# A change to a kernel

A Trainium2 kernel in raw Bass. Each change is traced through the code before it is run; then its result is given, and at the end why.

## The inputs

The reference program's inputs, by name, type and shape:

~~~text
L0_attn_x: float32 [8, 512, 128]
L0_attn_wq: float32 [128, 128]
L0_attn_bq: float32 [128]
L0_attn_wk: float32 [128, 128]
L0_attn_bk: float32 [128]
L0_attn_wv: float32 [128, 128]
L0_attn_bv: float32 [128]
L0_attn_wc: float32 [128, 128]
L0_attn_bc: float32 [128]
L0_ffn_router_w: float32 [8, 128]
L0_ffn_router_b: float32 [8]
L0_ffn_experts_inter: float32 [7, 128, 512]
L0_ffn_experts_out: float32 [7, 512, 128]
L1_attn_Wq: float32 [128, 128]
L1_attn_bq: float32 [128]
L1_attn_Wk: float32 [128, 128]
L1_attn_bk: float32 [128]
L1_attn_Wv: float32 [128, 128]
L1_attn_bv: float32 [128]
L1_attn_Wo: float32 [128, 128]
L1_attn_bo: float32 [128]
L1_ffn_signatures_raw: float32 [64, 128]
L1_ffn_knot_values: float32 [8]
L1_ffn_temperature: float32 [1]
L1_ffn_compress_w1: float32 [128, 32]
L1_ffn_compress_b1: float32 [32]
L1_ffn_compress_w2: float32 [32, 2]
L1_ffn_compress_b2: float32 [2]
L1_ffn_spline_w1: float32 [64, 2, 16]
L1_ffn_spline_b1: float32 [64, 16]
L1_ffn_spline_w2: float32 [64, 16, 1]
L1_ffn_spline_b2: float32 [64, 1]
L1_ffn_directions: float32 [64, 128]
L1_ffn_norm_gamma: float32 [128]
L1_ffn_norm_beta: float32 [128]
L1_ffn_output_scale: float32 [1]
L2_attn_Wq: float32 [128, 1024]
L2_attn_Wk: float32 [128, 1024]
L2_attn_Wv: float32 [128, 1024]
L2_attn_Wo: float32 [1024, 128]
L2_attn_bo: float32 [128]
L2_ffn_W: float32 [32, 128, 128]
L2_ffn_b: float32 [32, 128]
L2_ffn_ids: int32 [8]
L2_ffn_weights: float32 [8]
L3_attn_Wq: float32 [128, 128]
L3_attn_bq: float32 [128]
L3_attn_Wk: float32 [128, 128]
L3_attn_bk: float32 [128]
L3_attn_Wv: float32 [128, 128]
L3_attn_bv: float32 [128]
L3_ffn_gate_w: float32 [8, 128]
L3_ffn_w_up: float32 [8, 128, 512]
L3_ffn_w_down: float32 [8, 512, 128]
~~~

## The kernel

This version passes the check below. Parts that the changes do not touch are left out, as marked.

~~~python
from collections import namedtuple
from contextlib import ExitStack
import numpy as np
import concourse.bass as bass
import concourse.mybir as mybir
F32 = mybir.dt.float32
BF16 = mybir.dt.bfloat16
I32 = mybir.dt.int32
ALU = mybir.AluOpType
ACT = mybir.ActivationFunctionType
AX = mybir.AxisListType
P = 128
D = 128
B, L = 8, 512
TB = L // P
NT = B * TB
BT = 4
NB = 4
WT = NB * TB
EPS = 1e-5
KINDS = 8
class Chain:
# ... lines 23 to 28 left out
    def free(self, ins):
        ins.then_inc(self.sem, 1)
        self.n += 1
# ... lines 32 to 45 left out
class Norm:
    def __init__(self, nc, ctx, G, s, tag, psum=None, n=1, own_xb=True):
        sb = lambda name, shape, dt=F32: ctx.enter_context(nc.sbuf_tensor(f"{tag}_{name}", shape, dt))
        self.nc, self.G, self.s = nc, G, s
        self.n, self.tiles = n, n * TB
        self.xb = sb("xb", [P, self.tiles, D]) if own_xb else None
        self.stats = sb("stats", [P, self.tiles, 6])
        self.mv = sb("mv", [P, self.tiles, 2])
        self.ve = sb("ve", [P, self.tiles])
        self.rstd = sb("rstd", [P, self.tiles])
        self.xn = sb("xn", [P, self.tiles, D])
        self.xnT = sb("xnT", [P, n * L])
        self.psum = psum if psum is not None else [
            ctx.enter_context(nc.psum_tensor(f"{tag}_psT{i}", [P, L], F32))[:] for i in range(min(n, 2))]
# ... lines 60 to 62 left out
    def normalise(self, dve, do, src, dst):
        for k in range(self.n + 1):
            if k < self.n:
                self.tile_statistics(dve, do, src, k)
                self.aggregate(dve, do, k)
            if k:
                self.scale(dve, k, src, dst, k - 1)
    def tile_statistics(self, dve, do, src, k=0):
        for t in range(k * TB, k * TB + TB):
            do.free(dve.bn_stats(self.stats[:, t, :], src[:, t, :]))
    def aggregate(self, dve, do, k=0):
# ... lines 74 to 79 left out
    def scale(self, dve, turn, src, dst, k=0):
# ... lines 81 to 84 left out
    def gpsimd(self, pool, turn=1):
# ... lines 86 to 106 left out
    G = Shared()
    G.x, G.minus_half = sb("x", [P, NT + TB, D]), sb("minus_half", [P, TB])
    G.ident, G.ident16 = sb("ident", [P, P]), sb("ident16", [P, P], BF16)
    G.WcT, G.bcomb = sb("WcT", [D, D]), sb("bcomb", [P, D])
    G.M, G.gateT = sb("M", [D, KINDS, D]), sb("gateT", [D, KINDS])
    G.route = sb("route", [D, KINDS + NCT + COMP_H])
    G.table = sb("table", [NCT, T_ALL])
    G.knots, G.inv_temp, G.out_scale = sb("knots", [P, KINDS]), sb("inv_temp", [P, 1]), sb("out_scale", [P, 1])
    G.cb1, G.cw2, G.cb2 = sb("cb1", [P, COMP_H]), sb("cw2", [P, 2, COMP_H]), sb("cb2", [P, 2])
    G.half_gamma, G.half_beta, G.desc = sb("half_gamma", [P, D]), sb("half_beta", [P, D]), sb("desc", [P, KINDS])
# ... lines 117 to 180 left out
def adapters_prepare(nc, own, G, inp):
    K = inp["L2_ffn_ids"].shape[0]
    so = lambda n, shape, dt=F32: own.enter_context(nc.sbuf_tensor(n, shape, dt))
# ... lines 184 to 199 left out
        do = Chain(dve, s.sum_chain)
# ... lines 201 to 210 left out
    def turn(pe):
# ... lines 212 to 214 left out
def adapters_ffn(nc, G, tag):
    with ExitStack() as ctx:
        s = semaphores(nc, NORM_SEMS + "y_ready y_used")
        N = Norm(nc, ctx, G, s, tag, n=NB)
        y = [ctx.enter_context(nc.psum_tensor(f"{tag}_ps_y{i}", [P, TB, D], F32)) for i in range(2)]
        t1 = ctx.enter_context(nc.sbuf_tensor(tag + "_t", [P, WT, D], F32))
# ... lines 221 to 268 left out
def linear_experts_prepare(nc, own, G, inp):
    up, down = inp["L3_ffn_w_upT"], inp["L3_ffn_w_down"]
    E, I = up.shape[0], up.shape[1]
# ... lines 272 to 295 left out
    G.before = ctx.enter_context(nc.sbuf_tensor("before", [P, KINDS, KINDS], F32))
# ... lines 297 to 305 left out
def linear_experts_ffn(nc, G, tag):
    E = KINDS
    NY = 3
    with ExitStack() as ctx:
# ... lines 310 to 313 left out
        N = Norm(nc, ctx, G, s, tag, [psT[:]], n=NB)
        y = [ctx.enter_context(nc.psum_tensor(f"{tag}_y{i}", [P, 2, 4, D], F32)) for i in range(NY)]
        logits, probs, mask = sb("logits", [P, WT, E]), sb("probs", [P, WT, E]), sb("mask", [P, WT, E])
# ... lines 317 to 387 left out
    G.routerT, G.router_b = sb("routerT", [D, KINDS]), sb("router_b", [P, KINDS])
    G.upto, G.ones = sb("upto", [P, P]), sb("ones", [P, P])
    G.batch_no = sb("batch_no", [P, NT])
# ... lines 391 to 403 left out
def capacity_experts_ffn(nc, G, inp, tag):
    E = KINDS - 1
    I = inp["L0_ffn_experts_inter"].shape[2]
    C = I // P
    CAP = -(-B * L // KINDS)
    with ExitStack() as ctx:
# ... lines 410 to 415 left out
        with ExitStack() as own:
            s = semaphores(nc, NORM_SEMS + "logits_psum shifted exp_ready")
            N = Norm(nc, own, G, s, tag, n=NB)
            so = lambda n, shape, dt=F32: own.enter_context(nc.sbuf_tensor(f"{tag}_{n}", shape, dt))
            ps_l = own.enter_context(nc.psum_tensor(tag + "_ps_l", [P, 512], F32))
            logits, probs = so("logits", [P, WT, KINDS]), so("probs", [P, WT, KINDS])
# ... lines 422 to 472 left out
        with ExitStack() as own:
            so = lambda n, shape, dt=F32: own.enter_context(nc.sbuf_tensor(f"{tag}_{n}", shape, dt))
# ... lines 475 to 532 left out
        with ExitStack() as own:
            so = lambda n, shape, dt=F32: own.enter_context(nc.sbuf_tensor(f"{tag}_{n}", shape, dt))
# ... lines 535 to 594 left out
SB = 2
def segment_attention_prepare(nc, ctx, G, inp):
    sb = lambda n, shape, dt=F32: ctx.enter_context(nc.sbuf_tensor(n, shape, dt))
    G.seg_w = {n: sb(f"seg_{n}", [D, D]) for n in ("wq", "wk", "wv", "wc")}
    G.seg_bq, G.seg_bk = sb("seg_bq", [D, 1]), sb("seg_bk", [D, 1])
    G.seg_bv, G.seg_bc = sb("seg_bv", [P, D]), sb("seg_bc", [P, D])
    G.seg_P = sb("seg_P", [P, SB, TB, P])
# ... lines 602 to 613 left out
def segment_attention(nc, G, tag):
# ... lines 615 to 618 left out
    with ExitStack() as ctx:
# ... lines 620 to 624 left out
        N = Norm(nc, ctx, G, s, tag, [x[:] for x in k_ps], n=SB)
# ... lines 626 to 631 left out
        fT, t1 = sb("fT", [D, SB, L]), sb("t1", [P, SB, TB, D])
# ... lines 633 to 767 left out
def spline_prepare(nc, own, G, inp):
# ... lines 769 to 784 left out
    def load(dma):
        for to, of in loads:
            dma.dma_start(to, of).then_inc(s.sp_loaded, 16)
# ... lines 788 to 792 left out
        do = Chain(dve, s.sp_chain)
# ... lines 794 to 813 left out
def spline_ffn(nc, G, tag):
    NR = KINDS + NCT + COMP_H
    with ExitStack() as ctx:
# ... lines 817 to 820 left out
        with ExitStack() as own:
# ... lines 822 to 824 left out
            with nc.Fori(0, B // NB) as b:
                tiles = bass.ds(b * WT, WT)
                with nc.Block() as block:
                    @block.vector
                    def _(dve):
                        do = Chain(dve, s.v_chain)
                        N.vector(dve, do, b)
                        dve.wait_ge(s.xn_ready, WT)
# ... lines 833 to 856 left out
        with ExitStack() as own:
            so = lambda n, shape, dt=F32: own.enter_context(nc.sbuf_tensor(f"{tag}_{n}", shape, dt))
            s = semaphores(nc, "v_chain to_exp exp_ready pre_gelu gelu_ready pre_tanh tanh_ready")
# ... lines 860 to 864 left out
            with nc.Block() as block:
                @block.vector
                def _(dve):
                    do = Chain(dve, s.v_chain)
                    knot = lambda k: G.knots[:, k:k + 1].unsqueeze(2).to_broadcast(SH)
                    def calibrate(turn):
                        dve.tensor_scalar(sc[:], sc[:], G.inv_temp[:, 0:1], None, ALU.mult).then_inc(s.to_exp, 1)
                        dve.wait_ge(s.exp_ready, turn)
# ... lines 873 to 912 left out
                    dve.wait_ge(s.v_chain, do.n)
# ... lines 914 to 928 left out
        with ExitStack() as own:
            so = lambda n, shape, dt=F32: own.enter_context(nc.sbuf_tensor(f"{tag}_{n}", shape, dt))
# ... lines 931 to 937 left out
            with nc.Fori(0, B // NB) as b:
                tiles = bass.ds(b * WT, WT)
                with nc.Block() as block:
# ... lines 941 to 970 left out
                    def _(dve):
# ... lines 972 to 975 left out
                        dve.wait_ge(s.v_chain, do.n)
# ... lines 977 to 990 left out
                        dve.wait_ge(s.v_chain, do.n)
                        N.normalise(dve, do, y, xnb)
                        dve.wait_ge(s.xn_ready, WT)
# ... lines 994 to 999 left out
H, W8 = 16, 8
LANE = 64
SHIFT = 6 * W8
PRODUCTS = (("h", "h"), ("h", "m"), ("m", "h"), ("h", "l"), ("l", "h"), ("m", "m"))
def narrow_prepare(nc, ctx, G, inp, k):
# ... lines 1005 to 1007 left out
    G.nw = sb("w", [D, 3 * D])
    G.nb = sb("b", [P, 3 * D])
# ... lines 1010 to 1012 left out
        G.nwo, G.nbo = sb("wo", [D, D]), sb("bo", [P, D])
        G.rope = sb("rope", [P, 2, TB, W8 // 2])
        loads += [(G.nwo[:], inp[R + "Wo"]), (G.nbo[:], row_layout(inp[R + "bo"])), (G.rope[:], inp["rope"])]
    G.lanes = [sb(f"lanes{i}", [P, TB, 2 * H, LANE], BF16) for i in range(2)]
    G.v_pad = [sb(f"v_pad{i}", [P, TB, H, 32]) for i in range(2)]
    with ExitStack() as own:
        s = semaphores(nc, "nw_loaded lanes_cleared lanes_set")
        with nc.Block() as block:
            @block.sync
            def _(sp):
                for to, of in loads:
                    sp.dma_start(to, of).then_inc(s.nw_loaded, 16)
# ... lines 1025 to 1033 left out
            def _(dve):
                do = Chain(dve, s.lanes_set)
                do.free(dve.memset(G.lanes[0][:], 0.0))
                do(dve.memset(G.lanes[1][:], 0.0))
                for i in range(2):
                    do(dve.memset(G.lanes[i][:, :, H:, SHIFT:SHIFT + 3], 1.0))
# ... lines 1040 to 1043 left out
def narrow_attention(nc, G, k, tag):
    once = k == 1
    QH = 4
    LAG = 2
    PB = H // 2
    PAIRS = B * PB
    PU = 2 * TB
    UNITS = PAIRS * PU
# ... lines 1052 to 1057 stand in the diff
        s = semaphores(nc, "v_chain p_chain var_ready rstd_ready xn_ready xnT_psum xnT_ready "
                       "qkv_psum qkv_added rotated shift_cleared hi_ready lanes_ready hi_copied v_ready lanesT_psum "
                       "lanesT_ready score_psum max_ready shift_ready shiftedT_psum shiftedT_ready keys_psum "
                       "probs_ready pv_done sums_ready sumsT_psum out_ready first_ready inverse_ready normal_ready rest_ready "
                       "aoT_psum aoT_ready proj_psum x_added")
# ... lines 1063 to 1067 left out
        N = Norm(nc, ctx, G, s, tag, [ot_flat], own_xb=False)
        qkv = sb("qkv", [P, TB, 3 * H, W8])
# ... lines 1070 to 1073 left out
        if once:
            shiftedT = sb("shiftedT", [P, 2, L], BF16)
            ra, rb, rc = (sb(n, [P, TB, 2 * H, 4]) for n in ("ra", "rb", "rc"))
            sr, t1 = sb("sr", [P, TB, 2]), sb("t1", [P, TB, D])
# ... lines 1078 to 1080 left out
        qk = qkv[:, :, 0:2 * H, :]
        slot = lambda buf, i: G.lanes[buf][:, :, :, i * W8:(i + 1) * W8]
        q_slot = lambda buf, i: G.lanes[buf][:, :, 0:H, i * W8:(i + 1) * W8]
        k_slot = lambda buf, i: G.lanes[buf][:, :, H:, i * W8:(i + 1) * W8]
        of = lambda part, which: [i for i, pr in enumerate(PRODUCTS) if pr[which] == part]
        HI, MID = 0, 5
        x_of = lambda j: G.x[:, j * TB:(j + 1) * TB, :]
# ... lines 1088 to 1090 left out
        with nc.Block() as block:
            @block.tensor
            def _(pe):
                def norm_T(j):
                    pe.wait_ge(s.xn_ready, TB * (j + 1))
                    if j >= 2:
                        pe.wait_ge(s.out_ready, 4 * j - 5)
                    elif j:
                        pe.wait_ge(s.qkv_added, TB * j)
                    for t in range(TB):
                        last = pe.transpose(ot_ps[:, t, :], N.xn[:, t, :], G.ident[:])
                    last.then_inc(s.xnT_psum, 1)
                def qkv_product(j, t):
                    pe.wait_ge(s.xnT_ready, j + 1)
                    if t:
                        pe.wait_ge(s.qkv_added, TB * j + t)
                    pe.matmul(ot_flat[:, 0:3 * D], N.xnT[:, t * P:(t + 1) * P], G.nw[:], start=True, stop=True
                              ).then_inc(s.qkv_psum, 1)
# ... lines 1109 to 1116 stand in the diff
                        pe.wait_ge(s.hi_copied, j + 1)
                        if once and j:
                            pe.wait_ge(s.shift_cleared, j)
                    for w in range(2):
                        heads = slice(H * w + 2 * pair, H * w + 2 * pair + 2)
                        for t in range(TB):
                            last = pe.transpose(tr_ps[:, w, t * P:(t + 1) * P],
                                                G.lanes[j % 2][:, t, heads, :].rearrange("p h c -> p (h c)"),
                                                G.ident16[:])
# ... lines 1126 to 1132 stand in the diff
                    for t in range(TB):
                        last = pe.transpose(tr_ps[:, 0, t * P:(t + 1) * P],
                                            G.lanes[j % 2][:, t, 2 * pair:2 * pair + 2, :].rearrange("p h c -> p (h c)"),
                                            G.ident16[:])
                    last.then_inc(s.shiftedT_psum, 1)
# ... lines 1138 to 1141 left out
                def bank_free(n):
                    if n >= NA:
                        pe.wait_ge(s.max_ready if once else s.first_ready, n - NA + 1)
                def scores(g, t):
                    pe.wait_ge(s.lanesT_ready, g + 1)
# ... lines 1147 to 1150 left out
                def by_keys_and_score(p, i, a):
                    n = PU * p + 2 * i + a
                    pe.wait_ge(s.shiftedT_ready, p + 1)
                    if n >= 2:
                        pe.wait_ge(s.probs_ready, n - 1)
                    if p + LAG < PAIRS:
                        pe.wait_ge(s.lanesT_ready, p + LAG + 1)
                        bank_free(n + LAG * PU)
                    pe.matmul(st[a][:], lanesT[rows_of(a), p % NL, 1, i * P:(i + 1) * P],
                              shiftedT[rows_of(a), p % 2, :], start=True, stop=True).then_inc(s.keys_psum, 1)
                    if p + LAG < PAIRS:
                        score(n + LAG * PU)
                def by_keys(p, i, a):
                    n = PU * p + 2 * i + a
                    if n >= 2:
                        pe.wait_ge(s.probs_ready, n - 1)
                    pe.wait_ge(s.normal_ready, NORMS_BY_DVE * (p + 1))
                    pe.wait_ge(s.rest_ready, p + 1)
                    for t in range(TB):
                        last = pe.transpose(st[a][:, t * P:(t + 1) * P], first[:, p % NF, 2 * t + a, i * P:(i + 1) * P],
                                            G.ident[:])
                    last.then_inc(s.keys_psum, 1)
                def products(m):
                    q, kt = divmod(m, TB)
                    j = 2 * q // PB
                    if q * 2 % PB == 0 and kt == 0:
                        pe.wait_ge(s.v_ready, j + 1)
                    pe.wait_ge(s.probs_ready, PU * (2 * q + 1) + 2 * kt + 2)
                    if q and kt == 0:
                        pe.wait_ge(s.sums_ready, q)
                    for c in range(QH):
                        g = 2 * q + c // 2
                        last = pe.matmul(o_ps[32 * c:32 * c + 32, :], G.v_pad[j % 2][:, kt, 2 * g % H + c % 2, :],
                                         pT[:, (PU * g + 2 * kt + c % 2) % NP, :], start=(kt == 0), stop=(kt == TB - 1))
                    last.then_inc(s.pv_done, 1)
                def sums_T(q):
                    pe.wait_ge(s.sums_ready, q + 1)
                    if q:
                        pe.wait_ge(s.out_ready, q)
                    j, r = divmod(q, QH)
                    if r == QH - 1 and j + 2 < B + 1:
                        pe.wait_ge(s.qkv_added, TB * min(B, j + 2))
                    if once and r == 0 and j:
                        pe.wait_ge(s.x_added, j)
                    for t in range(TB):
                        last = pe.transpose(ot_ps[:, t, :], oT[:, t * P:(t + 1) * P], G.ident[:])
                    last.then_inc(s.sumsT_psum, 1)
                def heads_T(j):
                    pe.wait_ge(s.out_ready, QH * (j + 1))
                    for t in range(TB):
                        last = pe.transpose(ot_ps[:, t, :], ao[:, t].rearrange("p h w -> p (h w)"), G.ident[:])
                    last.then_inc(s.aoT_psum, 1)
                def output(j):
                    pe.wait_ge(s.aoT_ready, j + 1)
                    for t in range(TB):
                        last = pe.matmul(ot_ps[:, t, :], aoT[:, t * P:(t + 1) * P], G.nwo[:], start=True, stop=True)
                    last.then_inc(s.proj_psum, 1)
                norm_T(0)
                for t in range(TB):
                    qkv_product(0, t)
                for g in range(LAG):
                    lanes_T(g)
                    for t in range(TB):
                        scores(g, t)
                if once:
                    shifted_T(0)
                lanes_T(LAG)
# ... lines 1218 to 1251 stand in the diff
                if once:
                    heads_T(B - 1)
                    output(B - 1)
# ... lines 1255 to 1298 stand in the diff
                                      ).then_inc(s.max_ready, 1)
                def copy_lanes(g):
                    dve.wait_ge(s.lanesT_psum, g + 1)
                    if g >= NL:
                        dve.wait_ge(s.score_psum, PU * (g - NL + 1))
                    dve.tensor_copy(lanesT[:, g % NL], tr_ps[:]).then_inc(s.lanesT_ready, 1)
# ... lines 1305 to 1309 left out
                def normalise_first(g, u):
                    n = g % NR * PU + u
                    f = first[:, g % NF, u, :]
                    dve.tensor_scalar(f, f, rec1[:, n:n + 1], None, ALU.mult).then_inc(s.normal_ready, 1)
                def divide(q):
                    dve.wait_ge(s.sumsT_psum, q + 1)
                    if once and q and q % QH == 0:
                        dve.wait_ge(s.aoT_psum, q // QH)
                    o4 = ot_ps[:].rearrange("p t (j c) -> p t j c", c=32)
                    at = q % QH * QH
                    do(dve.reciprocal(rs[:], o4[:, :, :, W8]))
# ... lines 1321 to 1352 stand in the diff
                    for u in range(NORMS_BY_DVE):
# ... lines 1354 to 1393 stand in the diff
                def rotate(j, part):
                    x1, x2 = qkv[:, :, 0:2 * H, 0:4], qkv[:, :, 0:2 * H, 4:8]
                    cos, sin = (G.rope[:, i].unsqueeze(2).to_broadcast([P, TB, 2 * H, 4]) for i in range(2))
                    if part == 0:
                        pool.wait_ge(s.qkv_added, TB * (j + 1))
                        do.free(pool.tensor_tensor(ra[:], x1, cos, ALU.mult))
                        do.free(pool.tensor_tensor(rb[:], x2, sin, ALU.mult))
                        do(pool.tensor_tensor(rc[:], x1, sin, ALU.mult))
                    else:
                        do(pool.tensor_tensor(x2, x2, cos, ALU.mult))
                        do.free(pool.tensor_tensor(x2, rc[:], x2, ALU.add))
                        do(pool.tensor_tensor(x1, ra[:], rb[:], ALU.subtract))
                        pool.engine_nop().then_inc(s.rotated, 1)
                def clear_shift(j):
                    if j >= 2:
                        pool.wait_ge(s.shiftedT_psum, PB * (j - 1))
                    do(pool.memset(G.lanes[j % 2][:, :, 0:H, SHIFT:SHIFT + 3], 0.0))
                    pool.engine_nop().then_inc(s.shift_cleared, 1)
                def copy_v(j):
                    pool.wait_ge(s.qkv_added, TB * (j + 1))
                    if j >= 2:
                        pool.wait_ge(s.pv_done, TB * QH * (j - 1))
                    do(pool.tensor_copy(G.v_pad[j % 2][:, :, :, 0:W8], qkv[:, :, 2 * H:, :]))
                    pool.engine_nop().then_inc(s.v_ready, 1)
                def copy_high(j, which):
                    pool.wait_ge(s.hi_ready, j + 1)
# ... lines 1420 to 1422 left out
                    if which:
                        pool.engine_nop().then_inc(s.hi_copied, 1)
                def shift(g):
# ... lines 1426 to 1429 left out
                    pool.wait_ge(s.lanesT_psum, g + 1)
# ... lines 1431 to 1434 left out
                    pool.engine_nop().then_inc(s.shift_ready, 1)
                def normalise_rest(g):
# ... lines 1437 to 1440 left out
                    pool.engine_nop().then_inc(s.rest_ready, 1)
                N.gpsimd(pool, 1)
                pool.wait_ge(s.rstd_ready, 1)
                pool.wait_ge(s.xn_ready, TB)
# ... lines 1445 to 1456 left out
                for p in range(PAIRS):
                    j, r = divmod(p, PB)
                    if p + 1 < PAIRS:
                        if once:
# ... lines 1461 to 1463 left out
                    if j + 1 < B:
                        if once and r == 0:
                            clear_shift(j + 1)
                        if once and r in (1, 2):
                            rotate(j + 1, r - 1)
                        if r == 3:
                            copy_high(j + 1, 0)
# ... lines 1471 to 1477 stand in the diff
            def _(act):
                def copy_xnT(j):
                    act.wait_ge(s.xnT_psum, j + 1)
# ... lines 1481 to 1483 left out
                def copy_lanes(g):
                    act.wait_ge(s.lanesT_psum, g + 1)
                    if g >= NL:
                        act.wait_ge(s.keys_psum, PU * (g - NL + 1))
                        act.wait_ge(s.score_psum, PU * (g - NL + 1))
                    act.activation(lanesT[:, g % NL], tr_ps[:], ACT.Copy).then_inc(s.lanesT_ready, 1)
                def copy_shifted(g):
                    act.wait_ge(s.shiftedT_psum, g + 1)
                    if g >= 2:
                        act.wait_ge(s.keys_psum, PU * (g - 1))
                    act.activation(shiftedT[:, g % 2, :], tr_ps[:, 0, :], ACT.Copy).then_inc(s.shiftedT_ready, 1)
                def first_exp(n):
                    act.wait_ge(s.max_ready, n + 1)
                    g = n // PU
                    if g >= NF:
                        act.wait_ge(s.keys_psum, PU * (g - NF + 1))
                    act.activation(first[:, g % NF, n % PU, :], sa[n % NA][:], ACT.Exp, bias=neg_max[:, n:n + 1],
                                   accum_out=sum1[:, n % (NR * PU):n % (NR * PU) + 1]).then_inc(s.first_ready, 1)
                def probs(n):
                    act.wait_ge(s.keys_psum, n + 1)
                    g, kt = n // PU, n % PU // 2
                    if n >= NP:
                        act.wait_ge(s.pv_done, TB * ((g - NP // PU) // 2) + kt + 1)
                    act.activation(pT[:, n % NP, :], st[n % 2][:], ACT.Exp).then_inc(s.probs_ready, 1)
                def copy_sums(q):
                    act.wait_ge(s.pv_done, TB * (q + 1))
                    if q:
                        act.wait_ge(s.sumsT_psum, q)
                    act.activation(oT[:], o_ps[:], ACT.Copy).then_inc(s.sums_ready, 1)
# ... lines 1513 to 1518 left out
                if once:
                    copy_lanes(0)
                    copy_lanes(1)
                    copy_shifted(0)
                    copy_lanes(2)
                else:
                    for n in range(LAG * PU):
# ... lines 1526 to 1547 stand in the diff
                    copy_heads(B - 1)
        clear(nc, s)
WH = 64
NS = 2
def wide_prepare(nc, ctx, G, inp):
    sb = lambda n, shape, dt=F32: ctx.enter_context(nc.sbuf_tensor(f"w_{n}", shape, dt))
    I = H * WH
    G.ww = {n: sb(n, [D, I]) for n in ("Wq", "Wk", "Wv")}
    G.wwo, G.wbo = sb("wo", [P, I // P, D]), sb("bo", [P, D])
    G.alibi = sb("alibi", [P, H, L])
    slopes = (np.float32(1.0) / np.float32((2.0 ** 8) ** (1.0 / H)) ** np.arange(1, H + 1, dtype=np.float32))
    with ExitStack() as own:
        s = semaphores(nc, "ww_loaded distance_ready alibi_ready")
        distance = own.enter_context(nc.sbuf_tensor("w_distance", [P, L], F32))
        with nc.Block() as block:
# ... lines 1563 to 1577 left out
            def _(dve):
# ... lines 1579 to 1582 left out
                dve.wait_ge(s.alibi_ready, H)
        clear(nc, s)
def wide_attention(nc, G, tag):
    SCALE = float(WH) ** -0.5
    LAG = 2
    PB = H // 2
    PAIRS = BT * PB
    PU = 2 * TB
    UNITS = PAIRS * PU
    NF, NP = 3, 8
    with ExitStack() as ctx:
        sb = lambda n, shape, dt=F32: ctx.enter_context(nc.sbuf_tensor(f"{tag}_{n}", shape, dt))
        pb = lambda n, shape, dt=F32: ctx.enter_context(nc.psum_tensor(f"{tag}_ps_{n}", shape, dt))
        s = semaphores(nc, "v_chain p_chain var_ready rstd_ready xn_ready xnT_psum xnT_ready v_psum v_copied q_psum "
# ... lines 1597 to 1602 left out
        N = Norm(nc, ctx, G, s, tag, [misc[:]])
# ... lines 1604 to 1609 left out
        pairT, outT, t1 = sb("pairT", [P, 2, L]), sb("outT", [D, L]), sb("t1", [P, TB, D])
        def copy_xnT(act, j, buf):
            act.wait_ge(s.xnT_psum, j + 1)
            if j:
                act.wait_ge(s.k_psum, PB * j)
                act.wait_ge(s.v_psum, 2 * TB * j)
            act.activation(xnT[buf][:], misc[:], ACT.Copy).then_inc(s.xnT_ready, 1)
# ... lines 1617 to 1620 left out
        def copy_v(dve, n, buf):
            dve.wait_ge(s.v_psum, n + 1)
            if n >= 2 * TB:
                dve.wait_ge(s.pv_done, PU * PB * (n // (2 * TB)))
            t, half = n % (2 * TB) // 2, n % 2
            dve.tensor_copy(vw[buf][:, t, half * 512:(half + 1) * 512], misc[:]).then_inc(s.v_copied, 1)
# ... lines 1627 to 1651 left out
        with nc.Fori(0, B // BT) as b:
            tiles_of = lambda j: bass.ds(b * (BT * TB) + j * TB, TB)
            width = lambda t: (t + 1) * P
            with nc.Block() as block:
                @block.tensor
                def _(pe):
                    def project_q(g):
# ... lines 1659 to 1662 left out
                        if g >= LAG + 2:
                            if r == 1 and jp:
                                pe.wait_ge(s.x_added, jp)
# ... lines 1666 to 1689 left out
                    def by_keys(g, kt):
                        if kt == 0:
                            pe.wait_ge(s.normal_ready, PU * (g + 1))
                        for a in range(2):
                            n = PU * g + 2 * kt + a
                            if n >= 2:
                                pe.wait_ge(s.probs_ready, n - 1)
                            for t in range(kt, TB):
                                last = pe.transpose(st[a][:, t * P:(t + 1) * P], e[:, g % NF, 2 * t + a, kt * P:(kt + 1) * P],
                                                    G.ident[:])
                            last.then_inc(s.keys_psum, 1)
                    def products(g, kt):
                        j, pair = divmod(g, PB)
                        pe.wait_ge(s.probs_ready, PU * g + 2 * kt + 2)
                        if g >= 2 and kt == 0:
                            pe.wait_ge(s.pair_ready, g - 1)
                        if j and pair == 0 and kt == 0:
                            pe.wait_ge(s.v_copied, 2 * TB * j)
                        on = slice(kt * P, L)
                        for a in range(2):
                            c = (2 * pair + a) * WH
                            pe.matmul(o_ps[g % 2][a * WH:(a + 1) * WH, on], vw[j % 2][:, kt, c:c + WH],
                                      pT[:, (PU * g + 2 * kt + a) % NP, on],
                                      start=(kt == 0), stop=(kt == TB - 1)).then_inc(s.pv_done, 1)
                    def output(g):
                        pe.wait_ge(s.pair_ready, g + 1)
                        j, pair = divmod(g, PB)
                        if j and pair == 0:
                            pe.wait_ge(s.out_ready, j)
                        pe.matmul(acc_ps[:], G.wwo[:, pair, :], pairT[:, g % 2, :], start=(pair == 0),
                                  stop=(pair == PB - 1)).then_inc(s.acc_done, 1)
                    def out_T(j):
                        pe.wait_ge(s.out_ready, j + 1)
                        if j + 1 < BT:
                            pe.wait_ge(s.k_ready, PB * (j + 1) + LAG + 3)
# ... lines 1725 to 1729 left out
                    def norm_T(j):
                        pe.wait_ge(s.xn_ready, TB * (j + 1))
                        pe.wait_ge(s.k_ready, PB * j + 3 + LAG + 2)
                        for t in range(TB):
                            last = pe.transpose(misc[:, t * P:(t + 1) * P], N.xn[:, t, :], G.ident[:])
                        last.then_inc(s.xnT_psum, 1)
# ... lines 1736 to 1741 left out
                    for g in range(PAIRS):
                        j, r = divmod(g, PB)
                        for i in range(TB):
# ... lines 1745 to 1761 left out
                            if i >= 2 and r >= 4:
                                v = 2 * TB * j + 2 * (r - 4) + i - 2
                                if i == 2:
                                    pe.wait_ge(s.xnT_ready, j + 1)
                                    pe.wait_ge(s.k_ready, min(PAIRS, g + LAG + 2))
# ... lines 1767 to 1773 left out
                def _(dve):
# ... lines 1775 to 1800 left out
                    def add_to_x(j):
                        x = G.x[:, tiles_of(j), :]
                        do(dve.tensor_tensor(t1[:], x, G.wbo[:].unsqueeze(1).to_broadcast([P, TB, D]), ALU.add))
                        dve.wait_ge(s.outT_psum, j + 1)
                        dve.tensor_tensor(x, misc[:].rearrange("p (t d) -> p t d", d=D), t1[:], ALU.add
                                          ).then_inc(s.x_added, 1)
                        dve.wait_ge(s.x_added, j + 1)
# ... lines 1808 to 1845 left out
                def _(act):
# ... lines 1847 to 1871 left out
                    def copy_out(j):
                        act.wait_ge(s.acc_done, PB * (j + 1))
# ... lines 1874 to 1902 left out
        G = setup(nc, ctx, inp)
# ... lines 1904 to 1951 left out
~~~

## The check

Each version is built for the chip and then run in the instruction-level simulator with its race detector on. The run must end, and the outputs must be finite and agree with the reference within bounds. A version can fail by a data race, a semaphore race, a deadlock, NaN or inf, wrong values, a read of memory that it has not written, or a refusal by the build. The simulator fills memory that was never written with NaN and refuses most reads of bytes that still belong to an earlier tile. The race detector takes semaphore waits and drains, with what follows from them, as order. Queue order serves between TensorE's matmuls and transposes, except in the row-tile case below; on another engine it does not order a compute instruction's write after an earlier compute instruction's read, whatever the distance. It also counts as data races, when nothing orders them, two engines on one PSUM bank and 32-partition quadrant, reads included; two matmuls from different row tiles of one tiling mode into one bank and quadrant; and two Pool instructions in which different Q7 cores both read or both write the same 16 partitions, the cores being counted from each operand's start partition. A wait on an engine's compute instruction covers its earlier compute instructions. Most reads of SBUF or PSUM bytes last written under another tensor's name are refused, padding included.

## Change 1, to the kernel above

~~~diff
--- before.py
+++ after.py
@@ -1052,6 +1052,8 @@
     QUADS = PAIRS // 2
     NA, NL, NF, NP, NR = 3, 4, 3, 24, 4
     NORMS_BY_DVE = 6
+    QKV_AT = ((0, 3), (0, 6), (1, 2), (1, 3))
+    QKV_ADDED_AT = ((0, 4), (0, 7), (1, 2), (1, 4))
     with ExitStack() as ctx:
         sb = lambda n, shape, dt=F32: ctx.enter_context(nc.sbuf_tensor(f"{tag}_{n}", shape, dt))
         pb = lambda n, shape, dt=F32: ctx.enter_context(nc.psum_tensor(f"{tag}_ps_{n}", shape, dt))
@@ -1109,8 +1111,8 @@
                 def lanes_T(g):
                     if g:
                         pe.wait_ge(s.lanesT_ready, g)
-                    if once and g >= 2:
-                        pe.wait_ge(s.shiftedT_ready, g - 1)
+                    if once and g >= LAG:
+                        pe.wait_ge(s.shiftedT_ready, g - LAG + 1 if g == LAG else g - LAG)
                     j, pair = divmod(g, PB)
                     if pair == 0:
                         pe.wait_ge(s.lanes_ready, j + 1)
@@ -1126,7 +1128,7 @@
                     last.then_inc(s.lanesT_psum, 1)
                 def shifted_T(g):
                     pe.wait_ge(s.shift_ready, g + 1)
-                    pe.wait_ge(s.lanesT_ready, min(PAIRS, g + 2))
+                    pe.wait_ge(s.lanesT_ready, min(PAIRS, g + LAG + 1) if g else LAG)
                     if g:
                         pe.wait_ge(s.shiftedT_ready, g)
                     j, pair = divmod(g, PB)
@@ -1218,34 +1220,36 @@
                 for p in range(PAIRS):
                     j, r = divmod(p, PB)
                     more = j + 1 < B
-                    for i in range(TB):
+                    for slot_no in range(PU):
+                        i, a = divmod(slot_no, 2)
+                        at = (r, slot_no)
                         if once:
-                            by_keys_and_score(p, i, 0)
-                            by_keys_and_score(p, i, 1)
+                            by_keys_and_score(p, i, a)
                         else:
-                            by_keys(p, i, 0)
-                            if p + LAG < PAIRS:
+                            if a and p + LAG < PAIRS:
                                 scores(p + LAG, i)
-                            by_keys(p, i, 1)
-                        m = 2 * p + i // 2 - 3
-                        if i % 2 == 0 and m >= 0:
-                            products(m)
-                        if i == 0 and r == 0 and more:
-                            norm_T(j + 1)
-                        if i and r == 0 and more:
-                            qkv_product(j + 1, i - 1)
-                        if i == 0 and r == 1 and more:
-                            qkv_product(j + 1, TB - 1)
-                        if i == 1 and once and p + 1 < PAIRS:
+                            by_keys(p, i, a)
+                        if slot_no in (0, 4):
+                            m = 2 * p + slot_no // 4 - 3
+                            if m >= 0:
+                                products(m)
+                        if slot_no == (1 if once else 5) and p + LAG + 1 < PAIRS:
+                            lanes_T(p + LAG + 1)
+                        if once and slot_no == 5 and p + 1 < PAIRS:
                             shifted_T(p + 1)
-                        if i == 2 and p + LAG + 1 < PAIRS:
-                            lanes_T(p + LAG + 1)
-                        if i == 2 and p % 2 and p >= 3:
+                        if slot_no == 6 and p % 2 and p >= 3:
                             sums_T((p - 3) // 2)
-                        if once and r == 2 and j and i == 0:
-                            heads_T(j - 1)
-                        if once and r == 2 and j and i == 2:
-                            output(j - 1)
+                        if more:
+                            if at == (0, 2):
+                                norm_T(j + 1)
+                            for t, turn in enumerate(QKV_AT):
+                                if at == turn:
+                                    qkv_product(j + 1, t)
+                        if once and j:
+                            if at == (2, 2):
+                                heads_T(j - 1)
+                            if at == (2, 6):
+                                output(j - 1)
                 for m in range(2 * PAIRS - 3, 2 * PAIRS):
                     products(m)
                 sums_T(QUADS - 1)
@@ -1255,44 +1259,47 @@
             @block.vector
             def _(dve):
                 do = Chain(dve, s.v_chain)
-                def statistics(j):
-                    for t in range(TB):
-                        do.free(dve.bn_stats(N.stats[:, t, :], G.x[:, j * TB + t, :]))
-                def normalise(j):
-                    if j:
+                def statistics(j, t):
+                    do.free(dve.bn_stats(N.stats[:, t, :], G.x[:, j * TB + t, :]))
+                def normalise(j, t):
+                    if j and t == 0:
                         dve.wait_ge(s.xnT_psum, j)
                     dve.wait_ge(s.rstd_ready, j + 1)
-                    for t in range(TB):
-                        dve.tensor_scalar(N.xn[:, t, :], G.x[:, j * TB + t, :], N.mv[:, t, 0:1], N.rstd[:, t:t + 1],
-                                          ALU.subtract, ALU.mult).then_inc(s.xn_ready, 1)
+                    dve.tensor_scalar(N.xn[:, t, :], G.x[:, j * TB + t, :], N.mv[:, t, 0:1], N.rstd[:, t:t + 1],
+                                      ALU.subtract, ALU.mult).then_inc(s.xn_ready, 1)
                 def add_bias(j, t):
                     dve.wait_ge(s.qkv_psum, TB * j + t + 1)
                     if j and t == 0:
                         dve.wait_ge(s.v_ready, j)
                     dve.tensor_tensor(qkv[:, t].rearrange("p h w -> p (h w)"), ot_flat[:, 0:3 * D], G.nb[:], ALU.add
                                       ).then_inc(s.qkv_added, 1)
-                def split_high(j):
+                def split(j, step):
                     buf = j % 2
-                    if once:
-                        dve.wait_ge(s.rotated, j + 1)
+                    dve.wait_ge(s.v_chain, do.n)
+                    if step == 0:
+                        if once:
+                            dve.wait_ge(s.rotated, j + 1)
+                        else:
+                            dve.wait_ge(s.qkv_added, TB * (j + 1))
+                        if j >= 2:
+                            dve.wait_ge(s.lanesT_psum, PB * (j - 1))
+                            dve.wait_ge(s.hi_copied, j - 1)
+                            if once:
+                                dve.wait_ge(s.shiftedT_psum, PB * (j - 1))
+                        dve.tensor_copy(slot(buf, HI), qk).then_inc(s.hi_ready, 1)
+                    elif step == 1:
+                        dve.wait_ge(s.hi_ready, j + 1)
+                        do.free(dve.tensor_tensor(qk, qk, slot(buf, HI), ALU.subtract))
+                    elif step == 2:
+                        do.free(dve.tensor_copy(slot(buf, MID), qk))
+                    elif step == 3:
+                        do.free(dve.tensor_tensor(q_slot(buf, of("l", 0)[0]), qkv[:, :, 0:H, :], q_slot(buf, MID), ALU.subtract))
+                    elif step == 4:
+                        do.free(dve.tensor_tensor(k_slot(buf, of("l", 1)[0]), qkv[:, :, H:2 * H, :], k_slot(buf, MID), ALU.subtract))
                     else:
-                        dve.wait_ge(s.qkv_added, TB * (j + 1))
-                    if j >= 2:
-                        dve.wait_ge(s.lanesT_psum, PB * (j - 1))
-                        dve.wait_ge(s.hi_copied, j - 1)
-                        if once:
-                            dve.wait_ge(s.shiftedT_psum, PB * (j - 1))
-                    dve.tensor_copy(slot(buf, HI), qk).then_inc(s.hi_ready, 1)
-                    dve.wait_ge(s.hi_ready, j + 1)
-                    do(dve.tensor_tensor(qk, qk, slot(buf, HI), ALU.subtract))
-                def split_low(j):
-                    buf = j % 2
-                    do(dve.tensor_copy(slot(buf, MID), qk))
-                    do.free(dve.tensor_tensor(q_slot(buf, of("l", 0)[0]), qkv[:, :, 0:H, :], q_slot(buf, MID), ALU.subtract))
-                    do.free(dve.tensor_tensor(k_slot(buf, of("l", 1)[0]), qkv[:, :, H:2 * H, :], k_slot(buf, MID), ALU.subtract))
-                    do.free(dve.tensor_copy(q_slot(buf, of("m", 0)[0]), q_slot(buf, MID)))
-                    do(dve.tensor_copy(k_slot(buf, of("m", 1)[0]), k_slot(buf, MID)))
-                    dve.engine_nop().then_inc(s.lanes_ready, 1)
+                        do.free(dve.tensor_copy(q_slot(buf, of("m", 0)[0]), q_slot(buf, MID)))
+                        do(dve.tensor_copy(k_slot(buf, of("m", 1)[0]), k_slot(buf, MID)))
+                        dve.engine_nop().then_inc(s.lanes_ready, 1)
                 def maximum(n):
                     dve.wait_ge(s.score_psum, n + 1)
                     dve.tensor_reduce(neg_max[:, column(n):column(n) + 1], sa[n % NA][:], AX.X, ALU.max, negate=True
@@ -1321,32 +1328,38 @@
                     dve.tensor_tensor(ao[:, :, at:at + QH, :], o4[:, :, :, 0:W8],
                                       rs[:].unsqueeze(3).to_broadcast([P, TB, QH, W8]), ALU.mult
                                       ).then_inc(s.out_ready, 1)
-                def add_to_x(j):
-                    dve.wait_ge(s.out_ready, QH * (j + 1))
-                    if once:
-                        do(dve.tensor_tensor(t1[:], x_of(j), G.nbo[:].unsqueeze(1).to_broadcast([P, TB, D]), ALU.add))
+                def add_to_x(j, step):
+                    if once and step == 0:
+                        do.free(dve.tensor_tensor(t1[:], x_of(j), G.nbo[:].unsqueeze(1).to_broadcast([P, TB, D]), ALU.add))
+                    elif once:
+                        dve.wait_ge(s.v_chain, do.n)
                         dve.wait_ge(s.proj_psum, j + 1)
                         dve.tensor_tensor(x_of(j), ot_ps[:], t1[:], ALU.add).then_inc(s.x_added, 1)
-                    else:
+                    elif step == 1:
+                        dve.wait_ge(s.out_ready, QH * (j + 1))
                         dve.tensor_tensor(x_of(j), x_of(j), ao[:].rearrange("p t h w -> p t (h w)"), ALU.add
                                           ).then_inc(s.x_added, 1)
-                    dve.wait_ge(s.x_added, j + 1)
-                statistics(0)
+                        dve.wait_ge(s.x_added, j + 1)
+                for t in range(TB):
+                    statistics(0, t)
                 N.aggregate(dve, do)
-                statistics(1)
-                normalise(0)
+                for t in range(TB):
+                    statistics(1, t)
+                for t in range(TB):
+                    normalise(0, t)
                 dve.wait_ge(s.xn_ready, TB)
                 N.aggregate(dve, do)
                 for t in range(TB):
                     add_bias(0, t)
-                split_high(0)
-                split_low(0)
+                for step in range(6):
+                    split(0, step)
                 for g in range(LAG):
                     if not once:
                         copy_lanes(g)
                     for n in range(PU * g, PU * (g + 1)):
                         maximum(n)
-                normalise(1)
+                for t in range(TB):
+                    normalise(1, t)
                 if not once:
                     copy_lanes(LAG)
                     invert_sums(0)
@@ -1354,40 +1367,41 @@
                         normalise_first(0, u)
                 for p in range(PAIRS):
                     j, r = divmod(p, PB)
-                    more = j + 1 < B
-                    for i in range(TB):
-                        if i >= 2 and r == 0 and more:
-                            add_bias(j + 1, i - 2)
-                        if i < 2 and r == 1 and more:
-                            add_bias(j + 1, i + 2)
+                    for slot_no in range(PU):
+                        at = (r, slot_no)
                         if p + LAG < PAIRS:
-                            maximum(PU * (p + LAG) + 2 * i)
-                            maximum(PU * (p + LAG) + 2 * i + 1)
+                            maximum(PU * (p + LAG) + slot_no)
                         if not once and p + 1 < PAIRS:
-                            if i == 0:
+                            if slot_no == 0:
                                 invert_sums(p + 1)
-                            for u in (2 * i, 2 * i + 1):
-                                if u < NORMS_BY_DVE:
-                                    normalise_first(p + 1, u)
-                        if not once and i == 3 and p + LAG + 1 < PAIRS:
-                            copy_lanes(p + LAG + 1)
-                        if i == 3 and p % 2 and p >= 3:
+                            if slot_no < NORMS_BY_DVE:
+                                normalise_first(p + 1, slot_no)
+                            if slot_no == NORMS_BY_DVE and p + LAG + 1 < PAIRS:
+                                copy_lanes(p + LAG + 1)
+                        if slot_no == 7 and p % 2 and p >= 3:
                             divide((p - 3) // 2)
-                        if i == 0 and r == 3 and more:
-                            split_high(j + 1)
-                        if i == 1 and r == 3 and more:
-                            split_low(j + 1)
-                        if i == 3 and r == 2 and j:
-                            add_to_x(j - 1)
+                        if j and at == (2, 4):
+                            add_to_x(j - 1, 0)
+                        if j and at == (2, 7):
+                            add_to_x(j - 1, 1)
+                        if j + 1 < B:
+                            for t, turn in enumerate(QKV_ADDED_AT):
+                                if at == turn:
+                                    add_bias(j + 1, t)
+                            for step, turn in enumerate(((3, 1), (3, 3), (3, 5), (4, 1), (4, 3), (4, 5))):
+                                if at == turn:
+                                    split(j + 1, step)
                         if j + 2 < B:
-                            if i == 1 and r == 4:
-                                statistics(j + 2)
-                            if i == 1 and r == 5:
+                            for t, slots in enumerate((1, 2, 3, 5)):
+                                if at == (5, slots):
+                                    statistics(j + 2, t)
+                                if at == (7, slots):
+                                    normalise(j + 2, t)
+                            if at == (6, 1):
                                 N.aggregate(dve, do)
-                            if i == 1 and r == 6:
-                                normalise(j + 2)
                 divide(QUADS - 1)
-                add_to_x(B - 1)
+                add_to_x(B - 1, 0)
+                add_to_x(B - 1, 1)
             @block.gpsimd
             def _(pool):
                 do = Chain(pool, s.p_chain)
@@ -1471,7 +1485,7 @@
                             copy_v(j + 1)
                         if r == 4:
                             copy_high(j + 1, 1)
-                    if j + 2 < B and r == 5:
+                    if j + 2 < B and r == 6:
                         N.gpsimd(pool, j + 3)
                         pool.wait_ge(s.rstd_ready, j + 3)
             @block.scalar
@@ -1526,22 +1540,21 @@
                         first_exp(n)
                 for p in range(PAIRS):
                     j, r = divmod(p, PB)
-                    more = j + 1 < B
-                    for i in range(TB):
-                        if i == 1 and r == 0 and more:
+                    for slot_no in range(PU):
+                        at = (r, slot_no)
+                        n = PU * p + slot_no
+                        probs(n)
+                        if not once and p + LAG < PAIRS:
+                            first_exp(n + LAG * PU)
+                        if slot_no == 2 and p % 2 and p >= 3:
+                            copy_sums((p - 3) // 2)
+                        if once and slot_no == 2 and p + LAG + 1 < PAIRS:
+                            copy_lanes(p + LAG + 1)
+                        if once and slot_no == 6 and p + 1 < PAIRS:
+                            copy_shifted(p + 1)
+                        if at == (0, 2) and j + 1 < B:
                             copy_xnT(j + 1)
-                        if once and i == 2 and p + 1 < PAIRS:
-                            copy_shifted(p + 1)
-                        if once and i == 3 and p + LAG + 1 < PAIRS:
-                            copy_lanes(p + LAG + 1)
-                        for a in range(2):
-                            n = PU * p + 2 * i + a
-                            probs(n)
-                            if not once and p + LAG < PAIRS:
-                                first_exp(n + LAG * PU)
-                        if i == 1 and p % 2 and p >= 3:
-                            copy_sums((p - 3) // 2)
-                        if once and i == 1 and r == 2 and j:
+                        if once and at == (2, 3) and j:
                             copy_heads(j - 1)
                 copy_sums(QUADS - 1)
                 if once:
~~~

### Trace

**Step 1. Inventory, in diff order.**
- Constants: `QKV_AT`, `QKV_ADDED_AT` give (r, slot) turns for PE products and DVE bias adds.
- `lanes_T`: `shiftedT_ready` threshold changed; guards `tr_ps`.
- `shifted_T`: `lanesT_ready` threshold changed; guards `tr_ps`.
- PE loop: eight slots per pair. `lanes_T` moves before `shifted_T` (slots 1 and 5); `products` at 0 and 4; `sums_T` at 6; norm, qkv, heads and output re-timed, all on `ot_ps`/`ot_flat`.
- DVE helpers: statistics and normalise per t, split in six steps, `add_to_x` in two; `once` loses its `x_added` wait.
- DVE loop: `maximum` comes first in each slot; the rest is re-timed.
- Pool: `N.gpsimd` from r 5 to r 6.
- ACT loop: `probs` first, then the copies.
No tensor or shape is added, so space does not change.

**Step 2. Does `tr_ps` keep its alternation with `once`?**
PE order is lanes 0, lanes 1, shifted 0, lanes 2, then per p lanes p+3, shifted p+1. `lanes_T(2)` waits `shiftedT_ready` 1, which is shifted 0. `lanes_T(3)` waits 1; `lanes_T(p+3)` waits p+1, which covers shifted p. `shifted_T(1)` waits `lanesT_ready` 4, covering lanes 3; `shifted_T(p+1)` waits p+4. At the end `min(PAIRS, ...)` caps it at 64. `shifted_T(0)` waits 2. ACT copies in the same order: lanes at slot 2, shifted at slot 6. The thresholds match the copies.

**Step 3. Can the new turns deadlock?**
For p = 8: `norm_T(2)` at PE (0,2), `copy_xnT(2)` at ACT (0,2) after `probs` slot 2, and `qkv_product(2,0)` at (0,3) waits for it. Its bias add is DVE (0,4). Product 1 at (0,6) waits for that; add 1 at (0,7); product 2 at (1,2); add 2 at DVE (1,2); product 3 at (1,3); add 3 at (1,4). Each maximum ahead of these adds needs a score from the same PE slot or an earlier one. `copy_sums(q)` at slot 2 needs products through 4q+3 = 2p-3, issued at slot 0. `heads_T` (2,2) needs `divide(4j-1)` from (1,7); `output` (2,6) needs ACT (2,3). No cycle appears in these lines.

**Step 4. Do the split steps hold their order?**
Every `split` begins with `dve.wait_ge(s.v_chain, do.n)`, so step 2 sees step 1's `qk`, and steps 3 and 4 see MID. Step 1 also waits `hi_ready`. Step 5 waits for the reads of steps 3 and 4 before the next batch's bias adds. Lanes finish at (4,5); `lanes_T(8(j+1))` comes at r = 5 and waits `lanes_ready`. These accesses stay ordered.

**Step 5. Normalisation.**
Statistics are at r 5, aggregate at (6,1), Pool at r 6, normalise at r 7, and `norm_T` at r 0 of the next batch with `xn_ready` TB*(j+1). The `xn` overwrite waits `xnT_psum` j at t = 0, and later t follow on the same queue. The insides of `aggregate` and `gpsimd` are left out; the printed turns agree in order.

**Step 6. Who orders `ot_ps` between the last bias add and the next `sums_T`?**
Take j = 1, p = 9, r = 1. PE (1,3) issues `qkv_product(2,3)` into `ot_flat[:, 0:3 * D]`. DVE (1,4) reads it in `add_bias(2,3)`, raising `qkv_added` to 12. PE (1,6) issues `sums_T(3)`, which transposes into `ot_ps`, the storage that `ot_flat` names.
`sums_T(3)` waits `sums_ready` 4 and `out_ready` 3. Then `divmod(3, 4)` is (0, 3), so `qkv_added` is waited to `TB * min(B, 2)` = 8. That covers batches 0 and 1 only, while the read at risk is the increment from 11 to 12. The explicit wait does not close this.

**Step 7. How did the old text get by with 8?**
In the old DVE loop, i = 1 at r = 1 ran `add_bias(2,3)` first, then maxima in positions 2 and 3. Old PE reached `sums_T` at i = 2 after the score in position 5, whose `bank_free` with NA = 3 waits for the maximum in position 2. That maximum follows the bias add on DVE, and a wait on an engine's compute instruction covers its earlier compute instructions. The order was indirect.

**Step 8. Does the indirect order survive?**
Before new `sums_T(3)`, PE has run `by_keys_and_score` for slot 6: n = 78, `bank_free(94)` waits `max_ready` 92, so `maximum(91)` is finished. On DVE, `maximum(91)` is slot 3 of p = 9. Slot 4 runs `maximum(92)` and only then `add_bias(2,3)`. The wait therefore stops two DVE instructions short.

Other routes: `probs_ready` comes from ACT, which waits on `keys_psum` and `pv_done` there. `products(16)` at slot 4 waits `v_ready` 2, batch 1's V. `shifted_T(10)` waits Pool's `shift(10)`. Pool's `rotate(2,0)` does wait `qkv_added` 12, but stands after the p+1 work in its p = 9 trip; lines 1461 to 1463 and parts of `shift` are left out. `out_ready` 3 is `divide(2)` from p = 7. No printed route reaches the add.

**Step 9. The same place without `once`.**
`scores` for i = 2 at slot 5 needs `first_ready` through position 2. `by_keys` at slot 6 needs `probs(76)`, slot 4 on ACT, after `first_exp` of position 3 and hence the maximum of position 3. `lanes_T(12)` at slot 5 needs `copy_lanes(11)` from p = 8. `normal_ready` 60 comes from the previous pair. Again `add_bias(2,3)` after the position-4 maximum is uncovered.
PE writes bytes DVE may still be reading. The Trainium skill's page "PSUM — Partial Sum Buffer" says such same-bank, same-quadrant accesses by two engines must be semaphore-guarded, since the hardware neither arbitrates nor stalls.

**Step 10. The dropped `x_added` wait.**
With `once`, the t1 overwrite is covered by DVE waits between batches, such as those in `divide`. The last `x_added` increment, 8, has no printed waiter: `sums_T` waits at most 7. `clear(nc, s)` follows the block. Whether the block end or `clear` drains DVE is left out, so this is only a possible semaphore race, and later than p = 9.

**Step 11. Weighing.**
The `tr_ps` swap, split steps and turn order hold. The strongest finding is `sums_T(4j-1)` at (1,6) against `add_bias(j+1,3)` at (1,4) on `ot_ps`, first at p = 9. It is missing from the order on every schedule and in both modes. The tail semaphore comes after it. The forecast is a data race in PSUM.

Verdict before the run: it fails with a data race (chance of passing: 8 in 100).

### Result

The version failed with a data race.

~~~text
PsumBankConflict: PSUM bank conflict (core 0): PE WRITE(s4_ps_ot) and the earlier DVE READ(s4_ps_ot) both use PSUM bank 7, partitions 0-31, and nothing orders them: the earlier instruction is DVE instruction #1613 and engine PE is only synchronized with DVE instructions through #1611.
Prior Instruction I-8532 : DVE TensorTensor wait:S[qkv_psum]>=12 out=[dt.float32@s4_qkv_set+1152:[[1536, 128], [1, 384]]] in=[dt.float32@s4_ps_ot_set:[[512, 128], [1, 384]], dt.float32@n1_b_set:[[384, 128], [1, 384]]] op=AluOpType.add  update:S[qkv_added]++1
Current Instruction I-3826 :  PE Matmult wait:S[qkv_added]>=8 out=[dt.float32@s4_ps_ot_set:[[512, 128], [1, 128]]] in=[dt.float32@ident_set:[[128, 128], [1, 128]], dt.float32@s4_oT_set:[[512, 128], [1, 128]]] start_tensor_calc=True stop_tensor_calc=True is_transpose=True tile_size=(128, 128) tile_position=(0, 0) 
~~~

## Trying a fix

Steps 6 to 9 found this fault. PE's `sums_T(3)` transpose, waiting `qkv_added` at 8, overwrites `s4_ps_ot` while `add_bias(2,3)`, waiting `qkv_psum` at 12, may still read it; PE covers DVE through #1611, not #1613. Needed: 12. Step 10's dropped final `x_added` wait also returns.

~~~diff
--- before.py
+++ after.py
@@ -1192,5 +1192,5 @@
                     j, r = divmod(q, QH)
                     if r == QH - 1 and j + 2 < B + 1:
-                        pe.wait_ge(s.qkv_added, TB * min(B, j + 2))
+                        pe.wait_ge(s.qkv_added, TB * min(B, j + 3))
                     if once and r == 0 and j:
                         pe.wait_ge(s.x_added, j)
@@ -1403,4 +1403,5 @@
                 add_to_x(B - 1, 0)
                 add_to_x(B - 1, 1)
+                dve.wait_ge(s.x_added, B)
             @block.gpsimd
             def _(pool):
~~~

`sums_T(4j+3)` now waits for all four bias adds of batch j+2, capped at 32. At p = 9 the add in DVE slot 4 needs only a score that PE issues by slot 5, before `sums_T` in slot 6, so no cycle arises. The last `x_added`, 8, gets a waiter. Left-out Pool and ACT waits could still hide a second fault, but the printed orders hold. Chance of passing: 83 in 100.

The patched version passed the check.

The pass confirms that the raised `qkv_added` threshold closes the reported conflict; the patched version was not run on a chip. The threshold cures the fault, giving up only an unordered overlap of transpose and add. The forecast's "needs only a score" is incomplete: `add_bias(2, 3)` also waits for `qkv_psum` 12, from `qkv_product(2, 3)` at PE (1,3). The added `x_added` wait rests on Step 10's possible risk and was not tested alone; without `once` it repeats a wait.

## Why change 1 failed

Two engines on one PSUM bank and quadrant need an order between them: the check demands it, and so does the PSUM page named in Step 9. The passing kernel had it from position alone, because the bias add stood ahead of that trip's maxima and `bank_free` waited for one of those. By that page a chip neither arbitrates nor stalls and a colliding read mostly returns wrong data, so the result on a chip can be wrong when the two overlap (not run).

The trace in hindsight. The trace's forecast was right, and Steps 6 to 8 decided it. Step 3 is false for the mode without `once`: "needs a score from the same PE slot or an earlier one". There `scores(p + LAG, i)` is issued only when `a` is 1, so the maximum of slot 4 needs PE slot 5. No cycle follows from it, and the patched version's pass bears out, in the simulator, that none arises. Step 9, the same race without `once`, is not shown by the message and leans on the left-out body of `scores`. Step 10 found only a possible race over the last `x_added`; the patched version waits for it. Step 5 rested on left-out lines.

To carry over. When work on one engine is re-timed around another engine's reuse of a PSUM bank, recompute for each reuse which increment its wait must reach, and check whether a neighbouring wait had been supplying the order by position alone.
